# A change to a kernel

A Trainium2 kernel in raw Bass. Each change is traced through the code before it is run; then its result is given, and at the end why.

## The inputs

From the reference program:

~~~python
kernel_name = 'mk_decoder_postln_d1_seqx_r4_ef8fb2'
~~~

The reference program's inputs, by name, type and shape:

~~~text
x: float32 [16, 256, 256]
ctx_1024: float32 [16, 77, 256]
L0_attn_in_w: float32 [512, 256]
L0_attn_in_b: float32 [512]
L0_attn_conv_w: float32 [512, 1, 4]
L0_attn_conv_b: float32 [512]
L0_attn_xp_w: float32 [32, 512]
L0_attn_xp_b: float32 [32]
L0_attn_out_w: float32 [256, 16]
L0_attn_out_b: float32 [256]
L0_xattn_gamma_media: float32 [256]
L0_xattn_beta_media: float32 [256]
L0_xattn_gamma_lat: float32 [256]
L0_xattn_beta_lat: float32 [256]
L0_xattn_Wq: float32 [256, 1024]
L0_xattn_bq: float32 [1024]
L0_xattn_Wkv: float32 [256, 2048]
L0_xattn_bkv: float32 [2048]
L0_xattn_Wo: float32 [1024, 256]
L0_xattn_bo: float32 [256]
L0_ffn_expert_embeddings: float32 [8, 256]
L0_ffn_first_linear: float32 [8, 512, 256]
L0_ffn_second_linear: float32 [8, 256, 512]
~~~

## The kernel

This version passes the check below. Parts that the changes do not touch are left out, as marked.

~~~python
from contextlib import ExitStack
import numpy as np
import concourse.bass as bass
from concourse import mybir
F32 = mybir.dt.float32
F32R = mybir.dt.float32r
U32 = mybir.dt.uint32
ALU = mybir.AluOpType
ACT = mybir.ActivationFunctionType
AX = mybir.AxisListType
P = 128
B, S, D = 16, 256, 256
CTX = 77
H, DH = 8, 128
INNER = H * DH
DI, NST, TAPS = 512, 16, 4
E, I = 8, 512
NTOK = B * S
CAP = NTOK // E
EPS = 1e-5
KD = D // P
NT = S // P
NC = DI // P
KEYS = S + CTX
KCOL = KEYS + KEYS % 2
KT = 3
KROWS = [P, P, CTX]
ROW = D + 4
ST = CAP // P
QSCALE = float(DH) ** -0.5
S0, T0, AVB, WOB, G0, NG = 0, 2, 3, 4, 5, 3
V_INB, V_CW, V_CB, V_BQ, V_BK, V_BV = 0, 4, 20, 24, 32, 40
V_GM, V_BM, V_GL, V_BL, V_N = 48, 50, 52, 54, 56
UNITS = [
    [("k", 1, "att"), ("in", 0, "nxt"), ("q", 1, "att")],
    [("k", 2, "att"), ("v", 2, "att"), ("in", 1, "nxt")],
    [("k", 3, "att"), ("v", 3, "att"), ("q", 2, "att")],
    [("k", 4, "att"), ("v", 4, "att"), ("ctxT", 0, "nxt")],
    [("k", 5, "att"), ("q", 3, "att"), ("xp", 0, "nxt"), ("x2T", 0, "prv")],
    [("k", 6, "att"), ("v", 5, "att"), ("dots", 0, "prv"), ("op", 0, "nxt")],
    [("k", 7, "att"), ("ln", 0, "nxt")],
    [("k", 0, "nxt"), ("cum", 0, "prv"), ("q", 0, "nxt"), ("v", 0, "nxt"), ("v", 1, "nxt")],
]
TURN_AT = [1, 2, 1, 2, 1, 2, 1, 1]
FLAT = [u for slot in UNITS for u in slot]
assert len(FLAT) % NG == 0
def need(eng, sem, value):
    if isinstance(value, int) and value <= 0:
        return
    eng.wait_ge(sem, value)
def at(b, value):
    return isinstance(b, int) and b == value
def build(nc, x, xT, ctxt, in_w, xp_w, out_w, vecs, vec16, Wq, Wkv, Wo, bo, emb, W1, W2, out):
    slots = nc.dram_tensor("slots", (E * CAP + 4 * P, ROW), F32).ap()
    accd = nc.dram_tensor("accd", (NTOK + CAP, D), F32).ap()
    top = ExitStack()
    with top:
        def sb(name, shape, dt=F32, where=top):
            return where.enter_context(nc.sbuf_tensor(name, shape, dt))
        def sem(name):
            return top.enter_context(nc.semaphore(name))
        ps = top.enter_context(nc.psum_tensor("ps", [P, 8, 512], F32))
        ident = sb("ident", [P, P])
        powm = sb("powm", [P, 4])
        raw = sb("raw", [P, 2, 1024])
        MIXER = (("hp", [P, NC, S + TAPS - 1]),
                 ("cv", [P, NC, S]),
                 ("th", [P, NC, S]),
                 ("inw", [P, KD, DI]), ("xts", [P, KD, S]), ("xs", [P, NT, D]))
        mixer = ExitStack()
        hp, cv, th, inw, xts, xs = [sb(name, shape, F32, mixer) for name, shape in MIXER]
        mixer.close()
        w1_hi0 = sb("w1_hi0", [P, KD * I], F32R)
        w1_lo0 = sb("w1_lo0", [P, KD * I], F32R)
        w2_hi0 = sb("w2_hi0", [P, I // P * D], F32R)
        w2_lo0 = sb("w2_lo0", [P, I // P * D], F32R)
        xsl0 = sb("xsl0", [P, ST, ROW])
        assert sum(int(np.prod(shape[1:])) for _, shape in MIXER) <= 2 * KD * I + 2 * I // P * D + ST * ROW
        one = ExitStack()
        def s1(name, shape, dt=F32):
            return sb(name, shape, dt, one)
        w_hi = s1("w_hi", [P, 4, 2048], F32R)
        w_lo = s1("w_lo", [P, 4, 2048], F32R)
        xpr = s1("xpr", [P, NC, 2 * NST])
        xpw = s1("xpw", [P, NC, 80])
        oww = s1("oww", [NST + 1, D])
        vec = s1("vec", [P, V_N])
        v16 = s1("v16", [NST, 2])
        bor = s1("bor", [1, D])
        embt = s1("embt", [P, KD, E])
        upper = s1("upper", [P, P])
        ones = s1("ones", [P, P])
        iota8 = s1("iota8", [P, E])
        trash = s1("trash", [P, NT, 2])
        tokf = s1("tokf", [P, NT])
        cvec = s1("cvec", [P, D])
        initr = s1("initr", [P, ST, ROW])
        kv_hi = [s1(f"kv_hi{i}", [P, KD, KCOL], F32R) for i in range(2)]
        kv_lo = [s1(f"kv_lo{i}", [P, KD, KCOL], F32R) for i in range(2)]
        stage = ExitStack()
        staging = sb("staging", [P, 6, 1024], F32, stage)
        stage.close()
        v_hi = s1("v_hi", [P, KT, INNER], F32R)
        v_lo = s1("v_lo", [P, KT, INNER], F32R)
        q_hi = s1("q_hi", [P, 2, 2 * S], F32R)
        q_lo = s1("q_lo", [P, 2, 2 * S], F32R)
        k_hi = s1("k_hi", [P, 2, KCOL], F32R)
        k_lo = s1("k_lo", [P, 2, KCOL], F32R)
        prob = s1("prob", [P, 2, NT, KCOL])
        pT_hi = s1("pT_hi", [P, KT, S], F32R)
        pT_lo = s1("pT_lo", [P, KT, S], F32R)
        oT_hi = s1("oT_hi", [P, 2, S], F32R)
        oT_lo = s1("oT_lo", [P, 2, S], F32R)
        nmx = s1("nmx", [P, 2, NT])
        rsum = s1("rsum", [P, 2, NT])
        rinv = s1("rinv", [P, 2, NT])
        e1 = s1("e1", [NST, S])
        ut = s1("ut", [NST, S])
        th2 = s1("th2", [NST, S])
        gt = s1("gt", [NST, S])
        dec = s1("dec", [NST, S])
        inp = s1("inp", [NST, S])
        ys = s1("ys", [NST + 1, S])
        xa = s1("xa", [P, NT, D])
        lnp = s1("lnp", [P, NT, D])
        x1 = [s1(f"x1_{i}", [P, NT, D]) for i in range(2)]
        a_st = s1("a_st", [P, NT, 6])
        a_mv = s1("a_mv", [P, NT, 2])
        a_vv = s1("a_vv", [P, 2, NT])
        a_rs = s1("a_rs", [P, 2, NT])
        cxs = s1("cxs", [CTX, D])
        cxn = s1("cxn", [CTX, D])
        x_st = s1("x_st", [CTX, 6])
        x_mv = s1("x_mv", [CTX, 2])
        x_vv = s1("x_vv", [CTX, 1])
        x_rs = s1("x_rs", [CTX, 1])
        full = s1("full", [P, KD, KCOL])
        xb = s1("xb", [P, NT, D])
        c_st = s1("c_st", [P, NT, 6])
        c_mv = s1("c_mv", [P, NT, 2])
        c_vv = s1("c_vv", [P, NT])
        c_rs = s1("c_rs", [P, NT])
        xrow = s1("xrow", [P, NT, ROW])
        x2T = s1("x2T", [P, KD, S])
        m8 = s1("m8", [P, NT, 8])
        i8 = s1("i8", [P, NT, 8], U32)
        idxf = s1("idxf", [P, NT, 2])
        mask = s1("mask", [P, NT, 2, E])
        dd = s1("dd", [P, NT])
        w2u = s1("w2u", [P, NT])
        den = s1("den", [P, NT])
        wgt = s1("wgt", [P, NT, 2])
        gate = s1("gate", [P, NT])
        tot = s1("tot", [P, NT, E])
        seen = s1("seen", [P, NT, E])
        prod = s1("prod", [P, NT * 2, E])
        rank = s1("rank", [P, NT, 2])
        keep = s1("keep", [P, NT, 2])
        slot_a = s1("slot_a", [P, NT, 2])
        slot_b = s1("slot_b", [P, NT, 2])
        slot_u = s1("slot_u", [P, NT * 2], U32)
        one.close()
        two = ExitStack()
        def s2(name, shape, dt=F32):
            return sb(name, shape, dt, two)
        w1_hi = [w1_hi0, s2("w1_hi1", [P, KD * I], F32R)]
        w1_lo = [w1_lo0, s2("w1_lo1", [P, KD * I], F32R)]
        w2_hi = [w2_hi0, s2("w2_hi1", [P, I // P * D], F32R)]
        w2_lo = [w2_lo0, s2("w2_lo1", [P, I // P * D], F32R)]
        w1r, w2r = raw[:, 0, :], raw[:, 1, :]
        xsl = [xsl0, s2("xsl1", [P, ST, ROW])]
        xs_hi = s2("xs_hi", [P, KD, CAP], F32R)
        xs_lo = s2("xs_lo", [P, KD, CAP], F32R)
        h_hi = s2("h_hi", [P, I // P, CAP], F32R)
        h_lo = s2("h_lo", [P, I // P, CAP], F32R)
        yo = [s2(f"yo{i}", [P, ST, D]) for i in range(2)]
        ef = s2("ef", [P, 1])
        wa = s2("wa", [P, ST])
        wb = s2("wb", [P, ST])
        wsl = [s2(f"wsl{i}", [P, ST]) for i in range(2)]
        tku = [s2(f"tku{i}", [P, ST], U32) for i in range(2)]
        LR = 4
        LC = NTOK // (P * LR)
        fx = s2("fx", [P, LC, LR, D])
        f_st = s2("f_st", [P, LC, LR, 6])
        f_mv = s2("f_mv", [P, LC, LR, 2])
        f_vv = s2("f_vv", [P, LC, LR])
        f_rs = s2("f_rs", [P, LC, LR])
        f_nm = s2("f_nm", [P, LC, LR])
        two.close()
        vec_ld, inw_ld, xpr_ld, small_ld = sem("vec_ld"), sem("inw_ld"), sem("xpr_ld"), sem("small_ld")
        raw_ld = [sem(f"raw_ld{i}") for i in range(8)]
        xT_ld, x_ld, ctx_ld = sem("xT_ld"), sem("x_ld"), sem("ctx_ld")
        const_set, initr_set, init_st, zero_set = sem("const_set"), sem("initr_set"), sem("init_st"), sem("zero_set")
        w_hi_set, w_lo_set, xpw_set = sem("w_hi_set"), sem("w_lo_set"), sem("xpw_set")
        bvb_set, cvec_mm, cvec_set = sem("bvb_set"), sem("cvec_mm"), sem("cvec_set")
        passed, bq_set = sem("passed"), sem("bq_set")
        s_mm, nmx_set, exp_set, rinv_set, norm_set = (
            sem("s_mm"), sem("nmx_set"), sem("exp_set"), sem("rinv_set"), sem("norm_set"))
        t_mm, pTh_set, pTl_set, av_mm, oTh_set, oTl_set, wo_mm = (
            sem("t_mm"), sem("pTh_set"), sem("pTl_set"), sem("av_mm"), sem("oTh_set"), sem("oTl_set"), sem("wo_mm"))
        k_mm, kh_set, kl_set = sem("k_mm"), sem("kh_set"), sem("kl_set")
        q_mm, qh_set, ql_set = sem("q_mm"), sem("qh_set"), sem("ql_set")
        v_mm, vh_set, vl_set = sem("v_mm"), sem("vh_set"), sem("vl_set")
        in_mm, hp_set, tap_set, cv_set, th_set, h2_set = (
            sem("in_mm"), sem("hp_set"), [sem(f"tap_set{i}") for i in range(NC)], sem("cv_set"), sem("th_set"), sem("h2_set"))
        xp_mm, e1_set, ut_set, th2_set, dec_set, gt_set, inp_set, ys_set = (
            sem("xp_mm"), sem("e1_set"), sem("ut_set"), sem("th2_set"), sem("dec_set"), sem("gt_set"),
            sem("inp_set"), sem("ys_set"))
        op_mm, xa_set, ast_set, amv_set, avv_set, ars_set = (
            sem("op_mm"), sem("xa_set"), sem("ast_set"), sem("amv_set"), sem("avv_set"), sem("ars_set"))
        lnp_set, x1p_set, x1_set, ln_mm, lnf_set = (
            sem("lnp_set"), sem("x1p_set"), sem("x1_set"), sem("ln_mm"), sem("lnf_set"))
        xst_set, xmv_set, xvv_set, xrs_set, cxn_set, ctx_mm, cxf_set = (
            sem("xst_set"), sem("xmv_set"), sem("xvv_set"), sem("xrs_set"), sem("cxn_set"), sem("ctx_mm"), sem("cxf_set"))
        kvh_set, kvl_set = sem("kvh_set"), sem("kvl_set")
        xb_set, cst_set, cmv_set, cvv_set, crs_set, x2_set, x2_st = (
            sem("xb_set"), sem("cst_set"), sem("cmv_set"), sem("cvv_set"), sem("crs_set"), sem("x2_set"), sem("x2_st"))
        x2T_mm, x2T_set, dots_mm, m8_set, i8_set, idx_set, mask_set, dd_set, w2u_set, den_set, w1_set = (
# ... lines 220 to 233 left out
        def need_apart(eng, sem, value):
            need(eng, sem, value)
            if not isinstance(value, int):
                eng.sem_inc(passed, 1)
        def freed(name, idx, b):
            return {
                "k": (kl_set, 8 * b + idx + 1), "q": (ql_set, 4 * b + idx + 1), "v": (vl_set, 6 * b + idx + 1),
                "in": (hp_set, 2 * b + idx + 1), "ctxT": (cxf_set, b + 1), "xp": (inp_set, b + 1),
                "op": (xa_set, b + 1), "ln": (lnf_set, 2 * b + 2), "x2T": (x2T_set, b + 1),
                "dots": (i8_set, 2 * b + 2), "cum": (prod_set, b + 1),
            }[name]
        def batch_of(who, b):
            return {"att": b, "nxt": b + 1, "prv": b - 1}[who]
        def units(slot, have):
            at = sum(len(u) for u in UNITS[:slot])
            return [(*u, at + n) for n, u in enumerate(UNITS[slot]) if u[2] in have]
        def before(place, b, have, had):
            for n in range(place - NG, -1, -NG):
                if FLAT[n][2] in have:
                    return freed(FLAT[n][0], FLAT[n][1], batch_of(FLAT[n][2], b))
            for n in range(len(FLAT) - NG + place % NG, -1, -NG):
                if FLAT[n][2] in had:
                    return freed(FLAT[n][0], FLAT[n][1], batch_of(FLAT[n][2], b - 1))
            return None
        def bank(place):
            return ps[:, G0 + place % NG, :]
        def bodies(eng, body):
            nxt, prv, att = {"nxt"}, {"prv"}, {"att"}
            body(-1, 1, nxt, set())
            body(0, 0, att | nxt, nxt)
            with eng.Fori(0, (B - 2) // 2) as i:
                for u in range(2):
                    body(2 * i + 1 + u, (1 + u) % 2, att | nxt | prv, att | nxt if u == 0 else att | nxt | prv)
            body(B - 1, (B - 1) % 2, att | prv, att | nxt | prv)
            body(B, B % 2, prv, att | prv)
        def ap(t):
            return t.bitcast(F32)
# ... lines 271 to 276 left out
        CHUNKS = [(wkv_v[k][:, 0:INNER], 1, k) for k in range(KD)]
# ... lines 278 to 281 left out
        SPLIT_AT = [[], [], [], [], [0, 1, 2], [3, 4], [5], [6, 7]]
        def staged(c):
            return staging[:, c, :] if c < 6 else raw[:, c - 6, :]
        def wpart(w, which, k, lo_col, n):
            return w[:, which, 1024 * k + lo_col:1024 * k + lo_col + n]
        block = top.enter_context(nc.Block())
        @block.sync
        def _(sp):
# ... lines 290 to 308 left out
            def body(b, par, have, had):
                if "nxt" in have and not at(b, -1):
                    a = b + 1
                    need(sp, in_mm, 2 * a)
# ... lines 313 to 317 left out
                if at(b, 0):
# ... lines 319 to 321 left out
                    sp.dma_start(w2r, W2[0]).then_inc(w2r_ld, 16)
                if "prv" in have:
                    c = b - 1
                    need(sp, x2_set, 2 * c + 2)
# ... lines 326 to 360 left out
        def _(pe):
            def three(dst, hi1, lo1, hi2, lo2, first, last):
                pe.matmul(dst, hi1, lo2, start=first, stop=False, skip_group_check=True)
                pe.matmul(dst, lo1, hi2, start=False, stop=False, skip_group_check=True)
                return pe.matmul(dst, hi1, hi2, start=False, stop=last, skip_group_check=True)
            def scores(b, h):
                n = 8 * b + h
                need(pe, kl_set, n + 1)
                if h % 2 == 0:
                    need(pe, ql_set, 4 * b + h // 2 + 1)
                need(pe, exp_set, 2 * n)
                for t in range(NT):
                    c = (h % 2) * S + t * P
                    last = three(ps[:, S0 + t, 0:KCOL], q_hi[:, h // 2 % 2, c:c + P], q_lo[:, h // 2 % 2, c:c + P],
                                 k_hi[:, h % 2, :], k_lo[:, h % 2, :], True, True)
                last.then_inc(s_mm, 1)
# ... lines 377 to 390 left out
            def weighted(m, h, vdone):
                need(pe, pTl_set, 2 * m + 2)
                need(pe, vl_set, vdone)
                for j in range(KT):
                    r, c = KROWS[j], slice(h * DH, (h + 1) * DH)
                    last = three(ps[:, AVB, 0:S], v_hi[0:r, j, c], v_lo[0:r, j, c], pT_hi[0:r, j, :], pT_lo[0:r, j, :],
                                 j == 0, j == KT - 1)
                last.then_inc(av_mm, 1)
            def project(m, h):
                need(pe, oTl_set, m + 1)
                for t in range(NT):
                    c = slice(t * P, (t + 1) * P)
                    last = three(ps[:, WOB, t * D:(t + 1) * D], oT_hi[:, h % 2, c], oT_lo[:, h % 2, c],
                                 w_hi[:, 3, h * D:(h + 1) * D], w_lo[:, 3, h * D:(h + 1) * D],
                                 h == 0 and t == 0, h == H - 1)
                last.then_inc(wo_mm, 1)
            def unit(name, idx, bb, par, g):
# ... lines 408 to 452 left out
                if name == "ctxT":
# ... lines 454 to 456 left out
                    last.then_inc(ctx_mm, 1)
                if name == "ln":
                    need(pe, lnp_set, 2 * bb + 2)
                    for k in range(KD):
# ... lines 461 to 464 left out
                if name == "x2T":
# ... lines 466 to 470 left out
                    last.then_inc(x2T_mm, 1)
                if name == "dots":
                    need(pe, x2T_set, bb + 1)
                    for t in range(NT):
# ... lines 475 to 487 left out
            def body(b, par, have, had):
                for h in range(H):
                    m = 8 * b + h - 1
                    here = "att" in have
                    prev = here if h else "prv" in have
                    prev2 = here if h > 1 else "prv" in have
                    if here:
                        scores(b, h)
# ... lines 496 to 501 left out
                    for i, (name, idx, who, place) in enumerate(units(h, have) + [(None,) * 4]):
                        if i == min(TURN_AT[h], len(units(h, have))):
                            if at(b, 0) and h == 1:
                                pe.wait_ge(cvec_set, 1)
# ... lines 506 to 513 left out
                        if at(b, -1) and name in "kqv":
                            pe.wait_ge(w_lo_set, {"k": 2, "q": 4, "v": 6}[name])
                        unit(name, idx, batch_of(who, b), par if who == "att" else 1 - par, bank(place))
                    if at(b, -1) and h == 4:
                        pe.wait_ge(bvb_set, 1)
# ... lines 519 to 532 left out
            def rows(e, u, loaded):
                need(pe, xsl_ld[u], loaded)
                need(pe, xtl_set, 2 * e)
                for k in range(KD):
                    for s in range(ST):
                        last = pe.transpose(ps[:, k, s * P:(s + 1) * P], xsl[u][:, s, k * P:(k + 1) * P], ident[:])
                    last.then_inc(xt_mm, 1)
            def inner(e, u):
                need(pe, xtl_set, 2 * e + 2)
                need(pe, wl_set, 2 * e + 2)
                for i in range(I // P):
                    need(pe, hl_set, 4 * e - 3 + i)
                    for k in range(KD):
                        c = slice(k * I + i * P, k * I + (i + 1) * P)
                        last = three(ps[:, 2 + i, :], w1_hi[u][:, c], w1_lo[u][:, c], xs_hi[:, k, :], xs_lo[:, k, :],
                                     k == 0, k == KD - 1)
                    last.then_inc(h_mm, 1)
# ... lines 550 to 576 left out
        def _(act):
            IDN = ACT.Identity
            def unit(name, idx, bb, par, g):
# ... lines 580 to 622 left out
                if name == "ctxT":
# ... lines 624 to 628 left out
                    last.then_inc(cxf_set, 1)
                if name == "ln":
                    need(act, ln_mm, bb + 1)
                    need(act, kvl_set, 3 * bb)
# ... lines 633 to 636 left out
                if name == "x2T":
                    need(act, x2T_mm, bb + 1)
                    need(act, dots_mm, bb)
                    act.activation(x2T[:].rearrange("p k s -> p (k s)"), g, ACT.Copy).then_inc(x2T_set, 1)
                if name == "dots":
                    need(act, dd_set, bb + 1)
                    need(act, slot_set, bb)
                    act.activation(w2u[:], dd[:], ACT.Exp).then_inc(w2u_set, 1)
            def parts(e, u):
                need(act, w1r_ld, 16 * e + 16)
                need(act, h_mm, 4 * e - 4)
                act.activation(w1_hi[u][:], w1r, ACT.Copy).then_inc(wh_set, 1)
                need(act, w2r_ld, 16 * e + 16)
                need(act, o_mm, 2 * e - 2)
                act.activation(w2_hi[u][:], w2r, ACT.Copy).then_inc(wh_set, 1)
            def tanh_half(b, u):
                a = b + 1
                need(act, cv_set, 4 * a + 2 * u + 2)
                need(act, xp_mm, a)
                act.activation(th[:, 2 * u:2 * u + 2, :], cv[:, 2 * u:2 * u + 2, :], ACT.Tanh,
                               scale=0.5).then_inc(th_set, 1)
# ... lines 658 to 660 left out
            def body(b, par, have, had):
                for h in range(H):
                    n = 8 * b + h
                    here = "att" in have
                    prev = here if h else "prv" in have
                    prev2 = here if h > 1 else "prv" in have
                    if prev2:
                        need(act, av_mm, n - 1)
# ... lines 669 to 678 left out
                    for name, idx, who, place in todo[:here]:
                        unit(name, idx, batch_of(who, b), par if who == "att" else 1 - par, bank(place))
                    if prev:
                        need(act, av_mm, n - 1)
# ... lines 683 to 686 left out
                        act.activation(pT_hi[0:CTX, 2, :], ps[0:CTX, T0 + 1, 0:S], ACT.Copy).then_inc(pTh_set, 1)
                    if h == 2 and "nxt" in have:
                        tanh_half(b, 0)
                    for name, idx, who, place in todo[here:]:
                        unit(name, idx, batch_of(who, b), par if who == "att" else 1 - par, bank(place))
                    if h == 3 and "nxt" in have:
                        tanh_half(b, 1)
                    for c in SPLIT_AT[h] if at(b, -1) else ():
# ... lines 695 to 702 left out
            def xparts(e):
                for k in range(KD):
                    need(act, xt_mm, 2 * e + k + 1)
                    need(act, h_mm, 4 * e)
                    act.activation(xs_hi[:, k, :], ps[:, k, :], ACT.Copy).then_inc(xth_set, 1)
            def relu(e):
                for i in range(I // P):
                    need(act, h_mm, 4 * e + i + 1)
                    need(act, o_mm, 2 * e)
                    act.activation(h_hi[:, i, :], ps[:, 2 + i, :], ACT.Relu).then_inc(hh_set, 1)
            def result(e, u):
                need(act, wsl_set, e + 1)
                need(act, add_done, 64 * (e - 1))
                for s in range(ST):
                    if s % 2 == 0:
                        need(act, o_mm, 2 * e + s // 2 + 1)
                    act.activation(yo[u][:, s, :], ps[:, 6 + s // 2, (s % 2) * D:(s % 2 + 1) * D], ACT.Copy,
                                   scale=wsl[u][:, s:s + 1]).then_inc(yo_set, 1)
# ... lines 721 to 738 left out
                last.then_inc(fy_set, 1)
        @block.vector
        def _(dve):
            def minus(dst, src, hi):
                return dve.tensor_tensor(dst, src, ap(hi), ALU.subtract)
            def unit(name, idx, bb, par, g):
                if name == "k":
                    n = 8 * bb + idx
                    need(dve, kh_set, n + 1)
                    dve.scalar_tensor_tensor(out=k_lo[:, idx % 2, :], in0=g[:, 0:KCOL],
                                             scalar=vec[:, V_BK + idx:V_BK + idx + 1], in1=ap(k_hi[:, idx % 2, :]),
                                             op0=ALU.add, op1=ALU.subtract).then_inc(kl_set, 1)
                if name == "q":
                    need(dve, qh_set, 4 * bb + idx + 1)
                    for c in range(2):
                        h = 2 * idx + c
                        o = slice(c * S, (c + 1) * S)
                        last = dve.scalar_tensor_tensor(out=q_lo[:, idx % 2, o], in0=g[:, o],
                                                        scalar=vec[:, V_BQ + h:V_BQ + h + 1],
                                                        in1=ap(q_hi[:, idx % 2, o]), op0=ALU.add, op1=ALU.subtract)
                    last.then_inc(ql_set, 1)
                if name == "v":
                    j, half = idx % KT, idx // KT
                    o = (slice(0, KROWS[j]), j, slice(half * 512, (half + 1) * 512))
                    need(dve, vh_set, 6 * bb + idx + 1)
                    minus(v_lo[o], g[0:KROWS[j], :], v_hi[o]).then_inc(vl_set, 1)
                if name == "xp":
                    need(dve, e1_set, bb + 1)
                    dve.tensor_scalar(ut[:], g[32:32 + NST, 0:S], 0.5, v16[:, 1:2], ALU.mult,
                                      ALU.add).then_inc(ut_set, 1)
                    need(dve, th2_set, bb + 1)
                    dve.scalar_tensor_tensor(out=gt[:], in0=th2[:], scalar=1.0, in1=ut[:], op0=ALU.add,
                                             op1=ALU.mult).then_inc(gt_set, 1)
                    need(dve, gt_set, bb + 1)
                    dve.scalar_tensor_tensor(out=inp[:], in0=gt[:], scalar=0.25, in1=g[64:64 + NST, 0:S],
                                             op0=ALU.mult, op1=ALU.mult).then_inc(inp_set, 1)
                    need(dve, dec_set, bb + 1)
                    need(dve, inp_set, bb + 1)
                    need(dve, op_mm, bb)
                    dve.tensor_tensor_scan(ys[0:NST, :], dec[:], inp[:], 0.0, ALU.mult, ALU.add).then_inc(ys_set, 1)
                if name == "op":
                    need(dve, op_mm, bb + 1)
                    need(dve, x_ld, 16 * bb + 16)
                    dve.tensor_tensor(xa[:].rearrange("p t d -> p (t d)"), g, xs[:].rearrange("p t d -> p (t d)"),
                                      ALU.add).then_inc(xa_set, 1)
                    need(dve, xa_set, bb + 1)
                    for t in range(NT):
                        dve.bn_stats(a_st[:, t, :], xa[:, t, :]).then_inc(ast_set, 1)
                    for t in range(NT):
                        need_apart(dve, ast_set, 2 * bb + t + 1)
                        dve.bn_aggr(a_mv[:, t, :], a_st[:, t, :]).then_inc(amv_set, 1)
                    need(dve, amv_set, 2 * bb + 2)
                    dve.tensor_scalar(a_vv[:, 0, :], a_mv[:, :, 1], 1.0, EPS, ALU.mult, ALU.add).then_inc(avv_set, 1)
                    dve.tensor_scalar(a_vv[:, 1, :], a_mv[:, :, 1], 1.0 + EPS, EPS * EPS, ALU.mult,
                                      ALU.add).then_inc(avv_set, 1)
                if name == "dots":
                    need(dve, slot_set, bb)
                    need_apart(dve, dots_mm, bb + 1)
                    for t in range(NT):
                        dve.max(m8[:, t, :], g[:, t * E:(t + 1) * E]).then_inc(m8_set, 1)
                    for t in range(NT):
                        need_apart(dve, m8_set, 2 * bb + t + 1)
                        dve.max_index(i8[:, t, :], m8[:, t, :], g[:, t * E:(t + 1) * E]).then_inc(i8_set, 1)
                    dve.tensor_tensor(dd[:], m8[:, :, 1], m8[:, :, 0], ALU.subtract).then_inc(dd_set, 1)
                    need(dve, i8_set, 2 * bb + 2)
                    dve.tensor_copy(idxf[:], i8[:, :, 0:2]).then_inc(idx_set, 1)
                    need(dve, idx_set, bb + 1)
                    dve.tensor_tensor(mask[:], iota8[:].unsqueeze(1).unsqueeze(1).broadcast_to([P, NT, 2, E]),
                                      idxf[:].unsqueeze(3).broadcast_to([P, NT, 2, E]),
                                      ALU.is_equal).then_inc(mask_set, 1)
                if name == "cum":
                    need(dve, cum_mm, bb + 1)
                    cum = g[:, 0:NT * E].rearrange("p (t e) -> p t e", e=E)
                    dve.tensor_tensor(prod[:].rearrange("p (t c) e -> p t c e", c=2),
                                      cum.unsqueeze(2).broadcast_to([P, NT, 2, E]), mask[:],
                                      ALU.mult).then_inc(prod_set, 1)
                    need(dve, prod_set, bb + 1)
                    dve.tensor_reduce(rank[:].rearrange("p t c -> p (t c)"), prod[:], AX.X,
                                      ALU.add).then_inc(rank_set, 1)
            def tap(a, ct, k):
                w = vec[:, V_CW + 4 * ct + k:V_CW + 4 * ct + k + 1]
                need(dve, tap_set[ct], 3 * a + k)
                op = dve.scalar_tensor_tensor(out=cv[:, ct, :], in0=hp[:, ct, k:k + S], scalar=w, in1=cv[:, ct, :],
                                              op0=ALU.mult, op1=ALU.add)
                if k < TAPS - 1:
                    op.then_inc(tap_set[ct], 1)
                else:
                    op.then_inc(cv_set, 1)
            def silu(a, u):
                need(dve, th_set, 2 * a + u + 1)
                o = (slice(None), slice(2 * u, 2 * u + 2), slice(None))
                dve.scalar_tensor_tensor(out=th[o], in0=th[o], scalar=1.0, in1=cv[o], op0=ALU.add,
                                         op1=ALU.mult).then_inc(h2_set, 1)
            dve.wait_ge(vec_ld, 16)
            dve.tensor_scalar(vec[:, V_BQ:V_BQ + H], vec[:, V_BQ:V_BQ + H], QSCALE, None, ALU.mult).then_inc(bq_set, 1)
            dve.wait_ge(xpr_ld, 16)
            dve.memset(xpw[:], 0.0).then_inc(xpw_set, 1)
            dve.wait_ge(xpw_set, 1)
            dve.tensor_copy(xpw[:, :, 0:NST], xpr[:, :, 0:NST])
            dve.tensor_copy(xpw[:, :, 32:32 + NST], xpr[:, :, NST:2 * NST])
            dve.memset(xpw[:, :, 64:80], 1.0).then_inc(xpw_set, 1)
            dve.memset(hp[:, :, 0:TAPS - 1], 0.0)
            dve.memset(ys[:], 1.0)
            for i in range(2):
                for part in (kv_hi[i], kv_lo[i]):
                    last = dve.memset(ap(part[:, :, KEYS:KCOL]), 0.0)
            last.then_inc(zero_set, 1)
            dve.wait_ge(bq_set, 1)
            dve.wait_ge(small_ld, 64)
            dve.wait_ge(const_set, 1)
            def parts(e, u):
                need(dve, wh_set, 2 * e + 1)
                minus(w1_lo[u][:], w1r, w1_hi[u][:]).then_inc(wl_set, 1)
                need(dve, wh_set, 2 * e + 2)
                minus(w2_lo[u][:], w2r, w2_hi[u][:]).then_inc(wl_set, 1)
            def context_stats(b, par):
                need(dve, ctx_ld, 16 * b + 32)
                dve.bn_stats(x_st[:], cxs[:]).then_inc(xst_set, 1)
                need_apart(dve, xst_set, b + 2)
                dve.bn_aggr(x_mv[:], x_st[:]).then_inc(xmv_set, 1)
                need(dve, xmv_set, b + 2)
                dve.tensor_scalar(x_vv[:], x_mv[:, 1:2], EPS, None, ALU.add).then_inc(xvv_set, 1)
            def context_hi(b, par):
                need(dve, cxf_set, b + 2)
                need(dve, k_mm, 8 * b)
                dve.tensor_copy(kv_hi[1 - par][:, :, S:KEYS], full[:, :, S:KEYS]).then_inc(kvh_set, 1)
            def latents(b, par):
                need(dve, ars_set, b + 2)
                need(dve, ln_mm, b + 1)
                for t in range(NT):
                    dve.tensor_scalar(lnp[:, t, :], xa[:, t, :], a_mv[:, t, 0:1], a_rs[:, 1, t:t + 1],
                                      ALU.subtract, ALU.mult).then_inc(lnp_set, 1)
            def latents_hi(b, par):
                for k in range(KD):
                    need(dve, lnf_set, 2 * b + 3 + k)
                    dve.tensor_copy(kv_hi[1 - par][:, k, 0:S], full[:, k, 0:S]).then_inc(kvh_set, 1)
                need(dve, kvh_set, 3 * b + 6)
                minus(kv_lo[1 - par][:, 1, 0:S], full[:, 1, 0:S], kv_hi[1 - par][:, 1, 0:S]).then_inc(kvl_set, 1)
            def residual(b, par):
                need(dve, wo_mm, 8 * b)
                need(dve, x1_set, b)
                dve.tensor_tensor(xb[:].rearrange("p t d -> p (t d)"), ps[:, WOB, :],
                                  x1[1 - par][:].rearrange("p t d -> p (t d)"), ALU.add).then_inc(xb_set, 1)
            def residual_stats(b, par):
                need(dve, xb_set, b)
                for t in range(NT):
                    dve.bn_stats(c_st[:, t, :], xb[:, t, :]).then_inc(cst_set, 1)
                for t in range(NT):
                    need_apart(dve, cst_set, 2 * b - 1 + t)
                    dve.bn_aggr(c_mv[:, t, :], c_st[:, t, :]).then_inc(cmv_set, 1)
                need(dve, cmv_set, 2 * b)
                dve.tensor_scalar(c_vv[:], c_mv[:, :, 1], EPS, None, ALU.add).then_inc(cvv_set, 1)
            def first_weight(b, par):
                need(dve, w2u_set, b)
                dve.tensor_scalar(den[:], w2u[:], 1.0, None, ALU.add).then_inc(den_set, 1)
                need(dve, den_set, b)
                dve.reciprocal(wgt[:, :, 0], den[:]).then_inc(w1_set, 1)
            def t_(ct, k):
                return "nxt", lambda b, par: tap(b + 1, ct, k)
            STEPS_AT = {
                (0, "A"): [("nxt", context_stats)],
                (0, "D"): [t_(0, 1), t_(1, 1)],
                (1, "A"): [t_(0, 2)],
                (1, "B"): [t_(1, 2)],
                (1, "C"): [t_(0, 3)],
                (1, "D"): [t_(1, 3), ("prv", residual)],
                (2, "A"): [t_(2, 1)],
                (2, "B"): [t_(3, 1)],
                (2, "C"): [("prv", residual_stats), ("nxt", lambda b, par: silu(b + 1, 0))],
                (2, "D"): [t_(2, 2)],
                (3, "A"): [t_(3, 2)],
                (3, "B"): [t_(2, 3)],
                (3, "C"): [t_(3, 3)],
                (4, "A"): [("nxt", lambda b, par: silu(b + 1, 1))],
                (4, "C"): [("nxt", context_hi)],
                (6, "A"): [("nxt", latents), ("prv", first_weight)],
                (6, "D"): [("nxt", latents_hi)],
            }
            def steps(b, par, h, place, have):
                for who, step in STEPS_AT.get((h, place), ()):
                    if who in have:
                        step(b, par)
            def body(b, par, have, had):
                for h in range(H):
                    n = 8 * b + h
                    here = "att" in have
                    prev = here if h else "prv" in have
                    prev2 = here if h > 1 else "prv" in have
                    if here:
                        need(dve, s_mm, n + 1)
                        dve.tensor_reduce(nmx[:, h % 2, :], ps[:, S0:S0 + NT, 0:KEYS], AX.X, ALU.max,
                                          negate=True).then_inc(nmx_set, 1)
                    if prev2:
                        need(dve, oTh_set, n - 1)
                        minus(oT_lo[:, h % 2, :], ps[:, AVB, 0:S], oT_hi[:, h % 2, :]).then_inc(oTl_set, 1)
                    steps(b, par, h, "A", have)
                    if here:
                        need(dve, exp_set, 2 * n + 2)
                        dve.reciprocal(rinv[:, h % 2, :], rsum[:, h % 2, :]).then_inc(rinv_set, 1)
                    steps(b, par, h, "B", have)
                    todo = units(h, have)
                    for name, idx, who, place in todo[:here]:
                        unit(name, idx, batch_of(who, b), par if who == "att" else 1 - par, bank(place))
                    if prev:
                        need(dve, pTh_set, 2 * n - 1)
                        minus(pT_lo[:, 0:2, :].rearrange("p j s -> p (j s)"), ps[:, T0, :],
                              pT_hi[:, 0:2, :].rearrange("p j s -> p (j s)")).then_inc(pTl_set, 1)
                        need(dve, pTh_set, 2 * n)
                        minus(pT_lo[0:CTX, 2, :], ps[0:CTX, T0 + 1, 0:S], pT_hi[0:CTX, 2, :]).then_inc(pTl_set, 1)
                    steps(b, par, h, "C", have)
                    if at(b, B) and h == 3:
                        dve.wait_ge(x2_st, 16 * (B - 1))
                        dve.wait_ge(sc_done, 64 * (B - 1))
                        dve.wait_ge(crs_set, B)
                        for t in range(NT):
                            dve.tensor_scalar(xrow[:, t, 0:D], xb[:, t, :], c_mv[:, t, 0:1], c_rs[:, t:t + 1],
                                              ALU.subtract, ALU.mult).then_inc(x2_set, 1)
                    for name, idx, who, place in todo[here:]:
                        unit(name, idx, batch_of(who, b), par if who == "att" else 1 - par, bank(place))
                    steps(b, par, h, "D", have)
                    if at(b, B - 1) and h == 0:
                        parts(0, 0)
                    for c in SPLIT_AT[h] if at(b, -1) else ():
                        _, which, half = CHUNKS[c]
                        o = (slice(None), which, slice(1024 * half, 1024 * (half + 1)))
                        dve.wait_ge(w_hi_set, c + 1)
                        dve.scalar_tensor_tensor(out=w_lo[o], in0=staged(c), scalar=1.0 if which else QSCALE,
                                                 in1=ap(w_hi[o]), op0=ALU.mult, op1=ALU.subtract).then_inc(w_lo_set, 1)
                    if at(b, -1) and h == 1:
                        dve.tensor_copy(bvb, vec[:, V_BV:V_BV + H].unsqueeze(2).broadcast_to([P, H, P])
                                        ).then_inc(bvb_set, 1)
                    if at(b, -1) and h == 6:
                        dve.wait_ge(cvec_mm, 1)
                        dve.tensor_copy(cvec[:], ps[:, AVB, 0:D]).then_inc(cvec_set, 1)
            bodies(dve, body)
            def xparts(e):
                for k in range(KD):
                    need(dve, xth_set, 2 * e + k + 1)
                    minus(xs_lo[:, k, :], ps[:, k, :], xs_hi[:, k, :]).then_inc(xtl_set, 1)
            def relu(e):
                for i in range(I // P):
                    need(dve, hh_set, 4 * e + i + 1)
                    dve.scalar_tensor_tensor(out=h_lo[:, i, :], in0=ps[:, 2 + i, :], scalar=0.0, in1=ap(h_hi[:, i, :]),
                                             op0=ALU.max, op1=ALU.subtract).then_inc(hl_set, 1)
            def weights(e, u, half):
                need(dve, xsl_ld[u], half)
                need(dve, add_done, 64 * (e - 1))
                need(dve, yo_set, 4 * e - 4)
                dve.tensor_copy(tku[u][:], xsl[u][:, :, D]).then_inc(tku_set, 1)
                need(dve, ef_set, e + 1)
                dve.scalar_tensor_tensor(out=wa[:], in0=xsl[u][:, :, D + 3], scalar=ef[:], in1=xsl[u][:, :, D + 1],
                                         op0=ALU.is_equal, op1=ALU.mult).then_inc(wab_set, 1)
                dve.scalar_tensor_tensor(out=wb[:], in0=xsl[u][:, :, D + 3], scalar=ef[:], in1=xsl[u][:, :, D + 2],
                                         op0=ALU.not_equal, op1=ALU.mult).then_inc(wab_set, 1)
                need(dve, wab_set, 2 * e + 2)
                dve.tensor_tensor(wsl[u][:], wa[:], wb[:], ALU.add).then_inc(wsl_set, 1)
                dve.tensor_scalar(ef[:], ef[:], 1.0, None, ALU.add).then_inc(ef_set, 1)
            dve.wait_ge(xsl_ld[0], 16)
            dve.memset(ef[:], 0.0).then_inc(ef_set, 1)
            xparts(0)
            weights(0, 0, 16)
            parts(1, 1)
            relu(0)
            xparts(1)
            weights(1, 1, 16)
            with dve.Fori(1, E // 2) as i:
                for e, u, half in ((2 * i - 1, 1, 16 * i + 16), (2 * i, 0, 16 * i + 16)):
                    parts(e + 1, 1 - u)
                    relu(e)
                    xparts(e + 1)
                    weights(e + 1, 1 - u, half)
            relu(E - 1)
            for c in range(LC + 1):
                if c < LC:
                    dve.wait_ge(fx_ld[c], 16)
                    for r in range(LR):
                        last = dve.bn_stats(f_st[:, c, r, :], fx[:, c, r, :])
                    last.then_inc(fst_set, 1)
                if c:
                    dve.wait_ge(frs_set, c)
                    dve.scalar_tensor_tensor(out=f_nm[:, c - 1, :], in0=f_mv[:, c - 1, :, 0], scalar=-1.0,
                                             in1=f_rs[:, c - 1, :], op0=ALU.mult, op1=ALU.mult).then_inc(fnm_set, 1)
                if c < LC:
                    dve.wait_ge(fst_set, c + 1)
                    for r in range(LR):
                        last = dve.bn_aggr(f_mv[:, c, r, :], f_st[:, c, r, :])
                    last.then_inc(fmv_set, 1)
                    dve.wait_ge(fmv_set, c + 1)
                    dve.tensor_scalar(f_vv[:, c, :], f_mv[:, c, :, 1], EPS, None, ALU.add).then_inc(fvv_set, 1)
        @block.gpsimd
        def _(pool):
            pool.memset(ident[:], 0.0).then_inc(route_step, 1)
            pool.memset(upper[:], 1.0).then_inc(route_step, 1)
            pool.memset(ones[:], 1.0)
            pool.memset(powm[:], -0.5)
            pool.memset(seen[:], 0.0)
            pool.memset(initr[:], 0.0).then_inc(initr_set, 1)
            pool.iota(iota8[:], [[1, E]], 0, 0, allow_small_or_imprecise_dtypes=True)
            pool.iota(trash[:].rearrange("p t c -> p (t c)"), [[P, 2 * NT]], E * CAP, 1,
                      allow_small_or_imprecise_dtypes=True)
            pool.iota(tokf[:], [[P, NT]], 0, 1, allow_small_or_imprecise_dtypes=True)
            pool.wait_ge(route_step, 2)
            pool.affine_select(out=ident[:], in_=ident[:], compare_op=ALU.not_equal, fill=1.0, base=0,
                               pattern=[[-1, P]], channel_multiplier=1)
            pool.affine_select(out=upper[:], in_=upper[:], compare_op=ALU.is_ge, fill=0.0, base=0,
                               pattern=[[1, P]], channel_multiplier=-1).then_inc(const_set, 1)
            pool.wait_ge(initr_set, 1)
            pool.iota(initr[:, :, D], [[P, ST]], NTOK, 1, allow_small_or_imprecise_dtypes=True).then_inc(initr_set, 1)
            STEPS = 11
            def body(b, par, have, had):
                for h in range(H):
                    n = 8 * b + h
                    if h == 1 and "nxt" in have:
                        a = b + 1
                        need(pool, xvv_set, a + 1)
                        pool.tensor_tensor(x_rs[:], x_vv[:], powm[0:CTX, 0:1], ALU.pow).then_inc(xrs_set, 1)
                        need(pool, ctx_mm, a)
                        need_apart(pool, xrs_set, a + 1)
                        pool.tensor_scalar(cxn[:], cxs[:], x_mv[:, 0:1], x_rs[:], ALU.subtract,
                                           ALU.mult).then_inc(cxn_set, 1)
                    if h == 6 and "prv" in have:
                        need(pool, w1_set, b)
                        pool.tensor_tensor(wgt[:, :, 1], w2u[:], wgt[:, :, 0], ALU.mult).then_inc(route_step, 1)
                        r = 2 + STEPS * (b - 1)
                        need_apart(pool, route_step, r + 1)
                        pool.tensor_scalar(gate[:], wgt[:, :, 1], 0.0, None, ALU.is_gt).then_inc(route_step, 1)
                        need(pool, route_step, r + 2)
                        need(pool, mask_set, b)
                        pool.tensor_tensor(mask[:, :, 1, :], mask[:, :, 1, :],
                                           gate[:].unsqueeze(2).broadcast_to([P, NT, E]), ALU.mult
                                           ).then_inc(route_step, 1)
                        need_apart(pool, route_step, r + 3)
                        pool.tensor_tensor(tot[:], mask[:, :, 0, :], mask[:, :, 1, :], ALU.add).then_inc(tot_set, 1)
                        need(pool, tot_set, b)
                        need(pool, seen_set, 2 * b - 2)
                        pool.tensor_tensor(seen[:, 1, :], seen[:, 0, :], tot[:, 0, :], ALU.add).then_inc(seen_set, 1)
                        pool.tensor_copy(xrow[:, :, D], tokf[:])
                        pool.tensor_copy(xrow[:, :, D + 1:D + 3], wgt[:])
                        pool.tensor_copy(xrow[:, :, D + 3], idxf[:, :, 0]).then_inc(route_step, 1)
                        need_apart(pool, route_step, r + 4)
                        pool.tensor_scalar(tokf[:], tokf[:], float(S), 0.0, ALU.add, ALU.add)
                    if "att" in have:
                        need_apart(pool, rinv_set, n + 1)
                        for t in range(NT):
                            pool.tensor_scalar(prob[:, h % 2, t, 0:KEYS], prob[:, h % 2, t, 0:KEYS],
                                               rinv[:, h % 2, t:t + 1], 1.0, ALU.mult, ALU.mult).then_inc(norm_set, 1)
                    if h == 2 and "prv" in have:
                        need(pool, cvv_set, b)
                        pool.tensor_tensor(c_rs[:], c_vv[:], powm[:, 0:NT], ALU.pow).then_inc(crs_set, 1)
                    if h == 3 and "prv" in have:
                        need(pool, x2_st, 16 * (b - 1))
                        need(pool, sc_done, 64 * (b - 1))
                        need_apart(pool, crs_set, b)
                        for t in range(0 if at(b, B) else NT):
                            pool.tensor_scalar(xrow[:, t, 0:D], xb[:, t, :], c_mv[:, t, 0:1], c_rs[:, t:t + 1],
                                               ALU.subtract, ALU.mult).then_inc(x2_set, 1)
                    if "nxt" in have:
                        a = b + 1
                        if h == 4:
# ... lines 1098 to 1109 left out
                        if h == 7:
# ... lines 1111 to 1115 left out
                            pool.tensor_tensor(x1[1 - par][:], x1[1 - par][:],
                                               cvec[:].unsqueeze(1).broadcast_to([P, NT, D]),
                                               ALU.add).then_inc(x1_set, 1)
                    if h == 7 and "prv" in have:
                        r = 2 + STEPS * (b - 1) + 4
                        need(pool, cum_mm, b)
# ... lines 1122 to 1146 left out
            def add(e, u):
                need(pool, tku_set, e + 1)
                need(pool, add_done, 64 * e)
                for s in range(ST):
                    need_apart(pool, yo_set, 4 * e + s + 1)
                    pool.indirect_dma_start(accd, bass.IndirectOffsetOnAxis(tku[u][:, s:s + 1], 0), yo[u][:, s, :],
                                            None, compute_op=ALU.add).then_inc(add_done, 16)
# ... lines 1154 to 1161 left out
def kernel(**inputs):
# ... lines 1163 to 1165 left out
    def cols(v):
        return v.reshape(-1, P).T
    def blocks(m):
        return m.reshape(-1, P, m.shape[-1]).transpose(1, 0, 2)
# ... lines 1170 to 1195 left out
    for name, a in laid.items():
        a = np.ascontiguousarray(a)
        arrays[f"in_{name}"] = a
        args[name] = nc.dram_tensor(f"in_{name}", a.shape, mybir.dt.from_np(a.dtype), kind="ExternalInput").ap()
    out = nc.dram_tensor("out_0", (NTOK, D), F32, kind="ExternalOutput").ap()
# ... lines 1201 to 1204 left out
~~~

## The check

Each version is built for the chip and then run in the instruction-level simulator with its race detector on. The run must end, and the outputs must be finite and agree with the reference within bounds. A version can fail by a data race, a semaphore race, a deadlock, NaN or inf, wrong values, a read of memory that it has not written, or a refusal by the build. The simulator fills memory that was never written with NaN and refuses most reads of bytes that still belong to an earlier tile.

## Change 1, to the kernel above

~~~diff
--- before.py
+++ after.py
@@ -37,11 +37,11 @@
     [("k", 3, "att"), ("v", 3, "att"), ("q", 2, "att")],
     [("k", 4, "att"), ("v", 4, "att"), ("ctxT", 0, "nxt")],
     [("k", 5, "att"), ("q", 3, "att"), ("xp", 0, "nxt"), ("x2T", 0, "prv")],
-    [("k", 6, "att"), ("v", 5, "att"), ("dots", 0, "prv"), ("op", 0, "nxt")],
-    [("k", 7, "att"), ("ln", 0, "nxt")],
+    [("k", 6, "att"), ("v", 5, "att"), ("op", 0, "nxt")],
+    [("k", 7, "att"), ("ln", 0, "nxt"), ("dots", 0, "prv")],
     [("k", 0, "nxt"), ("cum", 0, "prv"), ("q", 0, "nxt"), ("v", 0, "nxt"), ("v", 1, "nxt")],
 ]
-TURN_AT = [1, 2, 1, 2, 1, 2, 1, 1]
+TURN_AT = [1, 2, 1, 2, 1, 2, 2, 2]
 FLAT = [u for slot in UNITS for u in slot]
 assert len(FLAT) % NG == 0
 def need(eng, sem, value):
~~~

### Trace

1. The diff, in order.
   - `UNITS[5]` loses `("dots", 0, "prv")`, leaving k6, v5, op.
   - `UNITS[6]` gains it at the end: k7, ln, dots. The touched state is the PSUM banks through `bank(place)`, the tiles `m8`, `i8`, `dd`, `w2u`, `idxf`, `mask`, and the semaphores `dots_mm`, `m8_set`, `i8_set`, `dd_set`, `w2u_set`, `idx_set`, `mask_set`.
   - `TURN_AT[6]` goes 1 to 2 and `TURN_AT[7]` goes 1 to 2. Both steer where PE puts its turn (partly left out).

2. Places in `FLAT`. The slot sizes were 3,3,3,3,4,4,2,5, which sum to 27; they are now 3,3,3,3,4,3,3,5, also 27, so `len(FLAT) % NG == 0` holds. Slot 5 starts at 16: k6=16, v5=17, op=18. Slot 6: k7=19, ln=20, dots=21. Slot 7 still starts at 22. Banks are `G0 + place % 3`: op moves from bank 4 (19) to bank 3 (18), k7 from 5 to 4, ln from 3 to 5, dots from 3 (18) to 3 (21).

3. Are banks handed over properly? `before` for dots at 21 looks at 18, op: `xa_set`, b'+1 with b' = b+1. DVE reads `g` for op only in the `xa` addition, which increments `xa_set`. ln at 20 looks at 17, v5: `vl_set`. k7 at 19 looks at 16, k6: `kl_set`. In slot 7, cum at 23 follows 20, ln: `lnf_set`, and q0 at 24 follows 21, dots: `i8_set, 2 * b + 2`. Each names the last reader of the bank, since the `dd` subtraction reads `m8` and not `g`. The table recomputes itself, so the bank question closes here.

4. Consumers of dots results and their places. DVE's dots unit ends with `dve.tensor_tensor(dd[:], ...).then_inc(dd_set, 1)`. ACT's dots unit runs `need(act, dd_set, bb + 1)` and then the Exp with `.then_inc(w2u_set, 1)`. DVE's `first_weight` runs `need(dve, w2u_set, b)`, and it sits in `(6, "A"): [("nxt", latents), ("prv", first_weight)]`. Pool at `h == 6` waits `w1_set`, `b`, which `first_weight` produces. Does slot 6 now contain both the consumer and its own producer on one engine?

5. DVE's order inside `body` at h=6: `tensor_reduce` for nmx, the `oT_lo` subtraction, then `steps(b, par, h, "A", have)`, then the rinv reciprocal, "B", then `todo[:here]` (k7), the `pT_lo` subtractions, "C", and then `todo[here:]`, which holds ln and dots. "A" therefore precedes the dots unit in DVE program order.

6. By hand for the first batch with `prv` in `have`: the loop at i=0, u=0 gives b=1. Dots is for bb = `batch_of("prv", 1)` = 0.
   - DVE at h=5: k6, v5, op. No dots now, so `dd_set` is 0.
   - DVE at h=6 "A": `latents` passes its own waits if Pool supplies `ars_set`; then `first_weight` waits `w2u_set >= 1`.
   - ACT reaches dots in its h=6 `todo[here:]` and needs `dd_set >= 1`.
   - `dd_set` reaches 1 only in DVE's dots unit, behind the blocked wait.
   
   Formerly dots ran at h=5 on both engines, so `w2u_set` reached 1 before the wait had to pass.

7. Could an earlier count satisfy the wait? Batches -1 and 0 have `have` = {nxt} and {att, nxt}, so no dots runs and `w2u_set` stays 0. The printed increments of `w2u_set` are only ACT's one. The wait value is symbolic inside `Fori`, and `need` skips only an int value of at most 0, so it is emitted. A DVE wait blocks its own queue; the Trainium skill describes the ScalarE and VectorE queues as strict FIFO, so the later max and subtract cannot overtake.

8. Middle and last trips would be the same: at b=8, `w2u_set >= 8` is wanted with 7 dots done; at b=16 (`have` = prv only) `here` is false, yet "A" still precedes all of `todo`. The cycle is independent of timing.

9. `TURN_AT[6]` = 2: PE's turn comes after k7 and ln. PE's turn body is partly left out, so whether it adds a wait of its own is not settled. `TURN_AT[7]` = 2 likewise places it after cum. PE changes cannot produce `dd_set`, so neither can release the cycle of step 6.

10. A race before that point? In batches -1 and 0 the only moves are the banks of op, k7 and ln, which step 3 covers with recomputed waits. The dots tiles are not yet touched. Nothing printed shows an earlier fault.

11. Weighing: the bank moves look covered. The certain fault is DVE waiting at h=6 "A" of b=1 on `w2u_set`, which needs ACT's Exp, which needs DVE's own later `dd_set` increment. The forecast is that the run stops in a deadlock in the first loop trip.

Verdict before the run: it deadlocks (chance of passing: 2 in 100).

### Result

The version deadlocked.

~~~text
DeadlockException: Deadlock detected!
simulate(): machine quiescent with 8 timeline(s) still parked — deadlock:
  Core 0: DVE waits for ACT, ACT waits for DVE.
  The program has branches, so an instruction said to be still to come may never run.
  Core 0: DVE is stuck at I-4918 (TensorScalarPtr, kernel.py:893): w2u_set (Sem200) is 0 and must be >= 1. ACT I-3561 (Activation, kernel.py:644) would add 1, but comes 1 instruction after I-3560, where ACT is stuck; 3 more instructions would add to it.
  Core 0: ACT is stuck at I-3560 (EventSemaphore, just before kernel.py:644): dd_set (Sem199) is 0 and must be >= 1. DVE I-4954 (TensorTensor, kernel.py:802) would add 1, but comes 18 instructions after I-4918, where DVE is stuck; 3 more instructions would add to it.
  Core 0: SP is stuck at I-6555 (FusedRegOps, just before kernel.py:326): x2_set (Sem190) is 2 and must be >= 4. PL I-5968 (TensorScalarPtr, kernel.py:1093) adds 1 on each pass of its loop, and PL is stuck in that loop at I-5995; 7 more instructions would add to it.
  Core 0: PL is stuck at I-5995 (TensorTensor, kernel.py:1061): w1_set (Sem202) is 0 and must be >= 1. DVE I-4920 (Reciprocal, kernel.py:895) would add 1, but comes 1 instruction after I-4918, where DVE is stuck; 3 more instructions would add to it.
  Core 0: PE is stuck at I-1356 (RegisterAlu, just before kernel.py:363): kl_set (Sem141) is 15 and must be >= 16. DVE I-4673 (TensorScalarPtr, kernel.py:748) adds 1 on each pass o
~~~

## Trying a fix

Step 6 of the trace: DVE I-4918 in `first_weight` wants `w2u_set` 1, ACT I-3560 wants `dd_set` 1, due at I-4954, 18 instructions behind. The reciprocal pair must follow `dots` yet still serve Pool's slot-6 `w1_set` wait, so (6, "D") fits.

~~~diff
--- before.py
+++ after.py
@@ -912,6 +912,6 @@
                 (4, "A"): [("nxt", lambda b, par: silu(b + 1, 1))],
                 (4, "C"): [("nxt", context_hi)],
-                (6, "A"): [("nxt", latents), ("prv", first_weight)],
-                (6, "D"): [("nxt", latents_hi)],
+                (6, "A"): [("nxt", latents)],
+                (6, "D"): [("nxt", latents_hi), ("prv", first_weight)],
             }
             def steps(b, par, h, place, have):
~~~

At "D" the `dots` unit has already raised `dd_set`, so ACT can reach its Exp and `w2u_set` rises without DVE. Pool gets `w1_set` later and normalises head 6 later, but nothing printed in DVE's slot 6 needs that. No count or tile changes. The risk is the left-out PE turn, which now follows `ln` and `cum`, and left-out Pool steps; no printed line closes a cycle there. Chance of passing: 86 in 100.

The patched version passed the check.

The run passes with the change kept whole, the `TURN_AT` values included. The patch cures the fault; it was not run on a chip. It gives up the early place of `first_weight`: it now follows `latents_hi`, so Pool's routing, and the head-6 normalisation queued behind it, also come behind the waits and copies of `latents_hi`. Placing it before `latents_hi` at "D" would also follow `dots`, but was not run. The pass does not show what the left-out PE turn waits on.

## Why change 1 failed

The rule comes from the code and the message: an engine cannot wait for an increment that depends on its own later instruction. Before the change, dots ran in slot 5 on both engines, ahead of slot 6 "A", and that place alone protected the wait in `first_weight`. The Trainium skill calls the ScalarE and VectorE queues strict FIFO, so a chip would hang too.

The trace in hindsight. The forecast was right. Steps 5 and 6 decided it, and both hold.

Step 2 is false in its banks. It says "op moves from bank 4 (19) to bank 3 (18), k7 from 5 to 4, ln from 3 to 5, dots from 3 (18) to 3 (21)". The tuple gives `G0` = 5, so with `G0 + place % NG` op moves from 6 to 5, k7 from 7 to 6, ln from 5 to 7, and dots stays in 5. The places are right, so step 3's predecessor pairs stand.

Step 4 is false where it says that the vector engine's dots unit ends with the `dd` subtraction: the copy into `idxf` and the comparison into `mask` follow it. The cycle is unaffected, since `dd_set` is still raised inside that unit.

Step 10 is false where it calls the banks of op, k7 and ln the only moves in batches -1 and 0. The new `TURN_AT` values also move PE's turn in batch 0; at h=7 that batch has no cum, so the turn comes after k0 and q0.

Step 9 touched the left-out turn body and left it open. The first result settles only that the deadlock comes first; the patched version keeps the new `TURN_AT` values and passes.

To carry over. When a unit moves to a later slot of a hand-scheduled kernel, list every step that consumes its result, and check that an engine which waits on that result still issues its own part of the work behind it before the wait, including for steps tied to fixed positions such as `(6, "A")`.
